# A change to a kernel

A Trainium2 kernel in Tile. Each change is traced through the code before it is run; then its result is given, and at the end why.

## The inputs

The reference program's inputs, by name, type and shape:

~~~text
L0_attn_x: float32 [2, 4096, 256]
L0_attn_sin: float32 [1024, 16]
L0_attn_cos: float32 [1024, 16]
L0_attn_decay: float32 [16, 2, 1]
L0_attn_Wq: float32 [256, 256]
L0_attn_Wv: float32 [256, 256]
L0_attn_Wo: float32 [256, 256]
L0_attn_Wg: float32 [256, 256]
L0_attn_ln_g: float32 [256]
L0_attn_ln_b: float32 [256]
L0_ffn_gate_W: float32 [256, 8]
L0_ffn_W1: float32 [8, 256, 512]
L0_ffn_b1: float32 [8, 512]
L0_ffn_W2: float32 [8, 512, 256]
L0_ffn_b2: float32 [8, 256]
~~~

## The kernel

This version passes the check below.

~~~python
from contextlib import ExitStack
import concourse.bass as bass
import concourse.tile as tile
from concourse import mybir
from concourse.bass import ds, ts
from concourse.masks import make_identity
from concourse._compat import with_exitstack
FP = mybir.dt.float32
I32 = mybir.dt.int32
AF = mybir.ActivationFunctionType
ALU = mybir.AluOpType
AX = mybir.AxisListType
P = 128
TB = 512
NT = TB // P
SL = 256
EPS = 1e-5
FEW = 5
LAG = 1
ENG = mybir.EngineType
IN_ORDER = {ENG.PE, ENG.DVE, ENG.Activation, ENG.SP}
SYNC = mybir.DependencyInfo(mybir.DependencyClass.Sync, mybir.DependencyReason.DATA)
GROUPS = (13, 3)
@with_exitstack
def kernel_body(
    ctx: ExitStack,
    tc: tile.TileContext,
    x: bass.AP,
    decay: bass.AP,
    wqT: bass.AP,
    wvT: bass.AP,
    wgT: bass.AP,
    woT: bass.AP,
    ln_g: bass.AP,
    ln_b: bass.AP,
    gate_w: bass.AP,
    w1: bass.AP,
    b1: bass.AP,
    w2: bass.AP,
    b2: bass.AP,
    out: bass.AP,
):
    nc = tc.nc
    B, L, D = x.shape
    H = decay.shape[0]
    E, _, F = w1.shape
    NC = D // P
    NF = F // P
    NB = B * L // TB
    BPS = L // TB
    DH = D // H
    assert sum(GROUPS) == NB
    xb = x.rearrange("b (n t p) d -> (b n) p t d", t=NT, p=P)
    ob = out.rearrange("b (n t p) d -> (b n) p t d", t=NT, p=P)
    const = ctx.enter_context(tc.tile_pool(name="const", bufs=1))
    ctx.enter_context(tc.manual_schedule(engines=IN_ORDER))
    work = ctx.enter_context(tc.tile_pool(name="work", bufs=2))
    small = ctx.enter_context(tc.tile_pool(name="small", bufs=2))
    slot = ctx.enter_context(tc.tile_pool(name="slot", bufs=2))
    ROW = D + 8
    KEPT = NC * F + D + NF + 1
    dram = ctx.enter_context(tc.tile_pool(name="dram", bufs=1, space=bass.MemoryType.DRAM))
    ps_a = ctx.enter_context(tc.tile_pool(name="ps_a", bufs=3, space=bass.MemoryType.PSUM))
    ps_y = ctx.enter_context(tc.tile_pool(name="ps_y", bufs=2, space=bass.MemoryType.PSUM))
    ps_s = ctx.enter_context(tc.tile_pool(name="ps_s", bufs=3, space=bass.MemoryType.PSUM))
    lam_col = const.tile([P, NC], FP, tag="lam_col", name="lam_col")
    x_tiles = {}
    def load_x(i):
        t = work.tile([P, NT, D], FP, tag="x", name=f"x_{i}", bufs=3)
        nc.sync.dma_start(out=t, in_=xb[i])
        x_tiles[i] = t
    def load_square(name, w):
        t = const.tile([P, NC, D], FP, tag=name, name=name)
        nc.scalar.dma_start(out=t, in_=w.rearrange("(c p) o -> p c o", p=P))
        return t
    load_x(0)
    lam_row = const.tile([1, H], FP, tag="lam_row", name="lam_row")
    nc.scalar.dma_start(out=lam_row, in_=decay[:, 1, :].rearrange("h x -> x h"))
    wv_sb = load_square("wv_sb", wvT)
    wg_sb = load_square("wg_sb", wgT)
    wq_sb = load_square("wq_sb", wqT)
    lng_sb = const.tile([P, NC], FP, tag="lng", name="lng_sb")
    nc.scalar.dma_start(out=lng_sb, in_=ln_g)
    lnb_sb = const.tile([P, NC], FP, tag="lnb", name="lnb_sb")
    nc.scalar.dma_start(out=lnb_sb, in_=ln_b)
    wo_sb = load_square("wo_sb", woT)
    gw_sb = const.tile([P, NC, E], FP, tag="gw", name="gw_sb")
    nc.scalar.dma_start(out=gw_sb, in_=gate_w.rearrange("(c p) e -> p c e", p=P))
    ident = const.tile([P, P], FP, tag="ident", name="ident")
    make_identity(nc, ident)
    ones = const.tile([P, P], FP, tag="ones", name="ones")
    nc.vector.memset(ones, 1.0)
    tri = const.tile([P, P], FP, tag="tri", name="tri")
    nc.gpsimd.affine_select(
        out=tri, in_=ones, compare_op=ALU.is_gt, fill=0.0, base=0,
        pattern=[[1, P]], channel_multiplier=-1,
    )
    half_neg = const.tile([P, NT, 1], FP, tag="half_neg", name="half_neg")
    nc.vector.memset(half_neg, -0.5)
    rank_sb = const.tile([P, NT, E], FP, tag="rank", name="rank_sb")
    for e in range(E):
        nc.vector.memset(rank_sb[:, :, e : e + 1], float(E - e))
    load_x(1)
    load_x(2)
    kept = const.tile([P, E, KEPT], FP, tag="kept", name="kept")
    w2_sb = const.tile([P, E, NF, D], FP, tag="w2_sb", name="w2_sb")
    for e in range(E):
        nc.vector.memset(kept[:, e, KEPT - 1 :], float(E - e))
    def keep(e, after):
        dma = nc.sync.dma_start(
            out=w2_sb[:, e, :, :], in_=w2[e].rearrange("(c p) d -> p c d", p=P)
        )
        if after is not None:
            tc.add_manual_dep(dma.ins, after, SYNC, reason="not all at once")
        at = 0
        for src, n in (
            (w1[e].rearrange("(c p) f -> p c f", p=P), NC),
            (b2[e : e + 1].partition_broadcast(P), 1),
            (b1[:, ts(e, NF)].unsqueeze(1), 1),
        ):
            size = n * src.shape[-1]
            nc.sync.dma_start(
                out=kept[:, e, at : at + size].rearrange("p (c f) -> p c f", c=n), in_=src
            )
            at += size
    nc.vector.tensor_scalar_mul(lng_sb, lng_sb, 0.5)
    nc.vector.tensor_scalar_mul(lnb_sb, lnb_sb, 0.5)
    MAXS = 21
    m_tab = const.tile([1, MAXS, E], FP, tag="m_tab", name="m_tab")
    nc.gpsimd.iota(m_tab, [[1, MAXS], [0, E]], base=0, channel_multiplier=0,
                   allow_small_or_imprecise_dtypes=True)
    e_tab = const.tile([1, MAXS, E], FP, tag="e_tab", name="e_tab")
    nc.gpsimd.iota(e_tab, [[0, MAXS], [1, E]], base=0, channel_multiplier=0,
                   allow_small_or_imprecise_dtypes=True)
    m_rows = const.tile([1, 4, E], FP, tag="m_rows", name="m_rows")
    nc.vector.tensor_scalar_mul(m_rows, m_tab[:, :4, :], float(SL))
    NONE = 2 * TB * max(GROUPS)
    zeros = const.tile([P, 1, D], FP, tag="zeros", name="zeros")
    nc.gpsimd.memset(zeros, 0.0)
    none = const.tile([P, 2 * E - 1, ROW - D], FP, tag="none", name="none")
    nc.gpsimd.iota(none, [[P, 2 * E - 1], [0, ROW - D]], base=NONE, channel_multiplier=1,
                   allow_small_or_imprecise_dtypes=True)
    nc.gpsimd.memset(none[:, :, 1:2], 0.0)
    def put_none(rows, k, n):
        rows = rows.rearrange("(n p) d -> p n d", p=P)
        return (
            nc.gpsimd.dma_start(out=rows[:, :, :D], in_=zeros.broadcast_to([P, n, D])),
            nc.gpsimd.dma_start(out=rows[:, :, D:], in_=none[:, k : k + n, :]),
        )
    no_rows = dram.tile([E * P, ROW], FP, tag="no_rows", name="no_rows")
    put_none(no_rows, 0, E)
    number = const.tile([P, NT, ROW - D], FP, tag="number", name="number")
    nc.gpsimd.iota(number, [[2 * P, NT], [0, ROW - D]], base=0, channel_multiplier=2,
                   allow_small_or_imprecise_dtypes=True)
    class Group:
        def __init__(self, k, n_blocks):
            self.k, self.n_blocks = k, n_blocks
            self.full = max(0, 4 * n_blocks - 7)
            self.rest = 8 * n_blocks + 7 - 2 * self.full
            assert self.rest <= MAXS
            self.cap = n_blocks * TB + P
            self.dump = E * self.cap
            rows = self.dump + (E - 1) * P
            self.xs = dram.tile([rows, ROW], FP, tag=f"xs_{k}", name=f"xs_{k}")
            self.ys = dram.tile(
                [NONE + (2 * E - 1) * P, D], FP, tag=f"ys_{k}", name=f"ys_{k}"
            )
            self.first = const.tile([P, E], FP, tag=f"first_{k}", name=f"first_{k}")
            nc.gpsimd.iota(self.first, [[self.cap, E]], base=0, channel_multiplier=0,
                           allow_small_or_imprecise_dtypes=True)
            self.base = self.first
            self.taken = const.tile([1, E], FP, tag=f"taken_{k}", name=f"taken_{k}")
            nc.vector.memset(self.taken, 0.0)
            self.filled = []
            self.stored = []
            self.dumps = const.tile([1, MAXS, 1], FP, tag=f"dumps_{k}", name=f"dumps_{k}")
            nc.vector.tensor_scalar(
                self.dumps, m_tab[:, :, 0:1], float(E - 1 - self.rest), 0.0, ALU.add, ALU.max
            )
            nc.vector.tensor_scalar(
                self.dumps, self.dumps, float(P), float(self.dump), ALU.mult, ALU.add
            )
            self.off = const.tile([1, MAXS, E], FP, tag=f"off_{k}", name=f"off_{k}")
            nc.vector.scalar_tensor_tensor(
                self.off, m_tab, float(P), self.dumps.broadcast_to([1, MAXS, E]),
                ALU.mult, ALU.subtract,
            )
        def put(self, dma):
            key = f"xs_{self.k}"
            tc.declare_no_dep(dma.ins, group=key, reason="rows of their own")
            tc.add_to_no_dep_group(key, dma.ins)
            self.filled.append(dma.ins.name)
        def put_none(self, row, e):
            self.put(nc.gpsimd.dma_start(out=self.xs[ds(row, P), :], in_=no_rows[ts(e, P), :]))
        def get(self, dma, writers):
            tc.add_to_no_dep_group(f"xs_{self.k}", dma.ins)
            for name in writers:
                tc.add_manual_dep(dma.ins, name, SYNC, reason="rows written before")
        def store(self, dma):
            key = f"ys_{self.k}"
            tc.declare_no_dep(dma.ins, group=key, reason="rows of their own")
            tc.add_to_no_dep_group(key, dma.ins)
            self.stored.append(dma.ins.name)
    groups = [Group(k, n) for k, n in enumerate(GROUPS)]
    for gr in groups:
        for dma in put_none(gr.xs[gr.dump :, :], E, E - 1):
            gr.put(dma)
    place = {}
    for gr in groups:
        for j in range(gr.n_blocks):
            place[len(place)] = (gr, j)
    def rstd_of(var, name):
        n = var.shape[1]
        r = small.tile([P, n, 1], FP, tag="rstd", name=f"rstd_{name}", bufs=4)
        nc.vector.tensor_scalar_add(r, var, EPS)
        nc.gpsimd.tensor_tensor(r, r, half_neg[:, :n, :], ALU.pow)
        return r
    def row_stats(src, name):
        mv = small.tile([P, NT, 2], FP, tag="mv", name=f"mv_{name}")
        for t in range(NT):
            st = small.tile([P, 6], FP, tag="bnst", name=f"bnst_{name}_{t}", bufs=4)
            nc.vector.bn_stats(st, src(t))
            nc.vector.bn_aggr(mv[:, t, :], st)
        return mv
    def normalise(dst, src, mv, r, name):
        less = small.tile([P, 2, 1], FP, tag="less2", name=f"less_{name}")
        nc.vector.scalar_tensor_tensor(
            less, mv[:, 2:, 0:1], -1.0, r[:, 2:, :], ALU.mult, ALU.mult
        )
        for t in range(2):
            nc.vector.tensor_scalar(
                dst[:, t, :], src(t), mv[:, t, 0:1], r[:, t, :], ALU.subtract, ALU.mult
            )
        for t in range(2, NT):
            nc.scalar.activation(
                dst[:, t, :], src(t), AF.Identity, bias=less[:, t - 2, :], scale=r[:, t, :]
            )
    def columns_of(src, dst, name):
        for c in range(NC):
            pt = ps_a.tile([P, TB], FP, tag="pa", name=f"pt_{name}_{c}")
            for t in range(NT):
                nc.tensor.transpose(pt[:, ts(t, P)], src[:, t, ts(c, P)], ident)
            nc.scalar.copy(dst[:, c, :], pt)
    def project(w, xT, o, name):
        ps = ps_a.tile([P, TB], FP, tag="pa", name=name)
        for c in range(NC):
            last = nc.tensor.matmul(
                ps, w[:, c, ts(o, P)], xT[:, c, :], start=(c == 0), stop=(c == NC - 1)
            )
        projected[0] = last.ins.name
        return ps
    projected = [None]
    states = {}
    x1s = {}
    slots = []
    def attention(i):
        x_t = x_tiles.pop(i)
        xT = work.tile([P, NC, TB], FP, tag="xT", name=f"xT_{i}")
        columns_of(x_t, xT, f"x_{i}")
        yield
        state = work.tile([P, NC, TB], FP, tag="state", name=f"state_{i}")
        for o in range(NC):
            v_ps = project(wv_sb, xT, o, f"v_{i}_{o}")
            first = i % BPS == 0
            nc.vector.tensor_tensor_scan(
                state[:, o, :],
                lam_col[:, o : o + 1].broadcast_to([P, TB]),
                v_ps,
                0.0 if first else states[i - 1][:, o, TB - 1 : TB],
                ALU.mult,
                ALU.add,
            )
        states[i] = state
        yield
        gate = work.tile([P, NC, TB], FP, tag="gate", name=f"gate_{i}")
        for o in range(NC):
            g_ps = project(wg_sb, xT, o, f"g_{i}_{o}")
            nc.scalar.activation(gate[:, o, :], g_ps, AF.Tanh, scale=0.5)
            nc.vector.scalar_tensor_tensor(
                gate[:, o, :], gate[:, o, :], 1.0, g_ps, ALU.add, ALU.mult
            )
        yield
        y = work.tile([P, NC, TB], FP, tag="y", name=f"y_{i}", bufs=1)
        for o in range(NC):
            q_ps = project(wq_sb, xT, o, f"q_{i}_{o}")
            nc.vector.tensor_tensor(y[:, o, :], q_ps, state[:, o, :], ALU.mult)
        yield
        yn = work.tile([P, NT, D], FP, tag="y", name=f"yn_{i}", bufs=1)
        yt = []
        for t2 in range(NT // 2):
            pt = ps_y.tile([P, 2, D], FP, tag="py", name=f"yt_{i}_{t2}")
            for u in range(2):
                for c in range(NC):
                    nc.tensor.transpose(
                        pt[:, u, ts(c, P)], y[:, c, ts(2 * t2 + u, P)], ident
                    )
            yt.append(pt)
        mv = row_stats(lambda t: yt[t // 2][:, t % 2, :], f"y{i}")
        r = rstd_of(mv[:, :, 1:2], f"y{i}")
        yield
        normalise(yn, lambda t: yt[t // 2][:, t % 2, :], mv, r, f"y{i}")
        yield
        yg = work.tile([P, NC, TB], FP, tag="yg", name=f"yg_{i}", bufs=1)
        for c in range(NC):
            pt = ps_a.tile([P, TB], FP, tag="pa", name=f"yc_{i}_{c}")
            for t in range(NT):
                nc.tensor.transpose(pt[:, ts(t, P)], yn[:, t, ts(c, P)], ident)
            nc.scalar.activation(
                yg[:, c, :], pt, AF.Identity,
                bias=lnb_sb[:, c : c + 1], scale=lng_sb[:, c : c + 1],
            )
            nc.vector.tensor_tensor(yg[:, c, :], yg[:, c, :], gate[:, c, :], ALU.mult)
        yield
        rr = work.tile([P, NT, ROW], FP, tag="x1", name=f"x1_{i}", bufs=3)
        nc.vector.tensor_scalar_add(rr[:, :, D:], number, float(2 * TB * place[i][1]))
        for t2 in range(NT // 2):
            o_ps = ps_a.tile([P, 2, D], FP, tag="pa", name=f"ao_{i}_{t2}")
            for u in range(2):
                for c in range(NC):
                    nc.tensor.matmul(
                        o_ps[:, u, :], yg[:, c, ts(2 * t2 + u, P)], wo_sb[:, c, :],
                        start=(c == 0), stop=(c == NC - 1),
                    )
            nc.vector.tensor_tensor(
                rr[:, 2 * t2 : 2 * t2 + 2, :D], o_ps, x_t[:, 2 * t2 : 2 * t2 + 2, :], ALU.add
            )
        x1 = rr
        mv = row_stats(lambda t: rr[:, t, :D], f"a{i}")
        r = rstd_of(mv[:, :, 1:2], f"a{i}")
        yield
        normalise(x1[:, :, :D], lambda t: rr[:, t, :D], mv, r, f"a{i}")
        x1s[i] = x1
        yield
        x1T = work.tile([P, NC, TB], FP, tag="x1T", name=f"x1T_{i}", bufs=1)
        columns_of(x1, x1T, f"x1_{i}")
        yield
        lg_ps = ps_a.tile([P, NT, E], FP, tag="pa", name=f"lg_{i}")
        for t in range(NT):
            for c in range(NC):
                nc.tensor.matmul(
                    lg_ps[:, t, :], x1T[:, c, ts(t, P)], gw_sb[:, c, :],
                    start=(c == 0), stop=(c == NC - 1),
                )
        def stat(name):
            return small.tile([P, NT, 1], FP, tag=name, name=f"{name}_{i}")
        def row(name):
            return small.tile([P, NT, E], FP, tag=name, name=f"{name}_{i}")
        def wide(s):
            return s.broadcast_to([P, NT, E])
        m = stat("m")
        nc.vector.tensor_reduce(m, lg_ps, AX.X, ALU.max)
        g = row("g")
        nc.vector.tensor_tensor(g, lg_ps, wide(m), ALU.subtract)
        nc.scalar.activation(g, g, AF.Exp)
        den = stat("den")
        nc.vector.tensor_reduce(den, g, AX.X, ALU.add)
        nc.vector.reciprocal(den, den)
        nc.vector.tensor_tensor(g, g, wide(den), ALU.mult)
        def largest(src, name, hot):
            top = stat(f"top{name}")
            nc.vector.tensor_reduce(top, src, AX.X, ALU.max)
            eq = row(f"eq{name}")
            nc.vector.tensor_tensor(eq, src, wide(top), ALU.is_equal)
            nc.vector.tensor_tensor(eq, eq, rank_sb, ALU.mult)
            best = stat(f"best{name}")
            nc.vector.tensor_reduce(best, eq, AX.X, ALU.max)
            nc.vector.tensor_tensor(hot, eq, wide(best), ALU.is_equal)
            return top, best
        hot = small.tile([P, 2, NT, E], FP, tag="hot", name=f"hot_{i}")
        top1, first = largest(g, "1", hot[:, 0])
        nc.vector.tensor_copy(x1[:, :, D + 1 : D + 2], first)
        rest = row("rest")
        nc.vector.scalar_tensor_tensor(rest, hot[:, 0], -2.0, g, ALU.mult, ALU.add)
        top2, _ = largest(rest, "2", hot[:, 1])
        tot = stat("tot")
        nc.vector.tensor_tensor(tot, top1, top2, ALU.add)
        nc.vector.tensor_scalar_add(tot, tot, 1e-8)
        nc.vector.reciprocal(tot, tot)
        second = x1[:, :, D + 3 : D + 4]
        nc.vector.tensor_tensor(second, top2, tot, ALU.mult)
        nc.vector.tensor_tensor(top1, top1, tot, ALU.mult)
        nc.vector.tensor_tensor(x1[:, :, D + 2 : D + 3], top1, second, ALU.subtract)
        gr, j = place[i]
        taken = row("took")
        nc.vector.tensor_tensor(taken, hot[:, 0], hot[:, 1], ALU.add)
        upto = small.tile([P, NT + 1, E], FP, tag="upto", name=f"upto_{i}")
        nc.vector.memset(upto[:, 0, :], 0.0)
        for t in range(NT):
            nc.vector.tensor_tensor(upto[:, t + 1, :], upto[:, t, :], taken[:, t, :], ALU.add)
        yield
        n_ps = ps_a.tile([P, NT + 1, E], FP, tag="pa", name=f"n_{i}")
        nc.tensor.matmul(n_ps, ones, upto, start=True, stop=False)
        nc.tensor.matmul(n_ps[:, :NT, :], tri, taken, start=False, stop=True)
        at = row("at")
        nc.vector.tensor_tensor(
            at, n_ps[:, :NT, :], gr.base.unsqueeze(1).broadcast_to([P, NT, E]), ALU.add
        )
        base = small.tile([P, E], FP, tag=f"base", name=f"base_{i}")
        nc.vector.tensor_tensor(base, n_ps[:, NT, :], gr.base, ALU.add)
        gr.base = base
        nc.vector.tensor_tensor(
            hot, hot, at.unsqueeze(1).broadcast_to([P, 2, NT, E]), ALU.mult
        )
        pos = small.tile([P, 2, NT, 1], I32, tag="pos", name=f"pos_{i}", bufs=3)
        with nc.allow_low_precision(reason="row numbers are whole and below 2 ** 24"):
            for k in range(2):
                nc.vector.tensor_reduce(pos[:, k], hot[:, k], AX.X, ALU.add)
        for t in range(NT):
            for k in range(2):
                gr.put(nc.gpsimd.indirect_dma_start(
                    out=gr.xs,
                    out_offset=bass.IndirectOffsetOnAxis(ap=pos[:, k, t, :], axis=0),
                    in_=x1s[i][:, t, :],
                    in_offset=None,
                ))
        schedule(gr, j)
        yield
    def schedule(gr, j):
        n = max(0, 4 * (j + 1) - 7) - max(0, 4 * j - 7)
        plan_slots(gr, f"{gr.k}_{j}", n, False)
        if j == gr.n_blocks - 1:
            ends = small.tile([1, E], I32, tag="s_ends", name=f"ends_{gr.k}")
            nc.vector.tensor_copy(ends, gr.base[:1, :])
            for e in range(E):
                row = nc.values_load(
                    ends[:, e : e + 1], engines=[ENG.Pool],
                    min_val=e * gr.cap, max_val=(e + 1) * gr.cap - P,
                )
                gr.put_none(row, e)
            plan_slots(gr, f"{gr.k}_rest", gr.rest, True)
    def plan_slots(gr, name, n, rest):
        if n == 0:
            return
        size = P if rest else SL
        def vec(tag, dtype=FP):
            return small.tile([1, E], dtype, tag=f"s_{tag}", name=f"{tag}_{name}")
        def tab(tag):
            return small.tile([1, MAXS, E], FP, tag=f"s_{tag}", name=f"{tag}_{name}")[:, :n, :]
        def wide(v):
            return v.unsqueeze(1).broadcast_to([1, n, E])
        rows = vec("rows", I32)
        nc.vector.scalar_tensor_tensor(
            rows, gr.base[:1, :], float(size - 1 if rest else 0), gr.first[:1, :],
            ALU.add, ALU.subtract,
        )
        full = vec("full", I32)
        nc.vector.tensor_single_scalar(
            full, rows, size.bit_length() - 1, ALU.logical_shift_right
        )
        if rest:
            nc.vector.tensor_scalar_mul(gr.taken, gr.taken, float(SL // P))
        free = vec("free")
        nc.vector.tensor_tensor(free, full, gr.taken, ALU.subtract)
        upto = vec("upto")
        nc.vector.tensor_tensor_scan(upto, ones[:1, :E], free, 0.0, ALU.mult, ALU.add)
        below = vec("below")
        nc.vector.tensor_tensor(below, upto, free, ALU.subtract)
        got = tab("got")
        nc.vector.tensor_tensor(got, wide(below), m_tab[:, :n, :], ALU.is_le)
        past = tab("past")
        nc.vector.tensor_tensor(past, wide(upto), m_tab[:, :n, :], ALU.is_le)
        nc.vector.tensor_tensor(got, got, past, ALU.subtract)
        row = vec("row")
        nc.vector.tensor_tensor(row, gr.taken, below, ALU.subtract)
        nc.vector.scalar_tensor_tensor(
            row, row, float(size), gr.first[:1, :], ALU.mult, ALU.add
        )
        if not rest:
            took = vec("take")
            nc.vector.tensor_reduce(took, got.rearrange("x m e -> x e m"), AX.X, ALU.add)
            nc.vector.tensor_tensor(gr.taken, gr.taken, took, ALU.add)
        off = gr.off if rest else m_rows
        nc.vector.tensor_tensor(past, wide(row), off[:, :n, :], ALU.add)
        nc.vector.tensor_tensor(past, past, got, ALU.mult)
        at = small.tile([1, MAXS, 1], FP, tag="s_at", name=f"at_{name}")[:, :n, :]
        nc.vector.tensor_reduce(at, past, AX.X, ALU.add)
        plan = small.tile([1, 2, MAXS, 1], I32, tag="s_plan", name=f"plan_{name}", bufs=5)
        if rest:
            nc.vector.tensor_tensor(plan[:, 0, :n, :], at, gr.dumps[:, :n, :], ALU.add)
        else:
            nc.vector.tensor_copy(plan[:, 0, :n, :], at)
        nc.vector.tensor_tensor(got, got, e_tab[:, :n, :], ALU.mult)
        with nc.allow_low_precision(reason="expert numbers"):
            nc.vector.tensor_reduce(plan[:, 1, :n, :], got, AX.X, ALU.add)
        for m in range(n):
            slots.append((gr, f"{name}_{m}", plan, m, size, gr.filled))
        gr.filled = []
    def load_slot(s):
        gr, name, plan, m, size, writers = s
        row = nc.values_load(
            plan[0:1, 0, m, :], engines=[ENG.SP],
            min_val=0, max_val=gr.dump + (E - 1) * P - size,
        )
        xg = slot.tile([P, SL // P, ROW], FP, tag="xg", name=f"xg_{name}", bufs=4)
        xg = xg[:, : size // P, :]
        gr.get(
            nc.sync.dma_start(
                out=xg, in_=gr.xs[ds(row, size), :].rearrange("(p t) d -> p t d", p=P),
            ),
            writers,
        )
        return gr, name, plan, m, size, xg
    def slot_columns(s):
        gr, name, plan, m, size, xg = s
        xgT = slot.tile([P, NC, SL], FP, tag="xgT", name=f"xgT_{name}")[:, :, :size]
        pt = ps_s.tile([P, NC, SL], FP, tag="ps", name=f"xt_{name}")[:, :, :size]
        for c in range(NC):
            for t in range(size // P):
                nc.tensor.transpose(pt[:, c, ts(t, P)], xg[:, t, ts(c, P)], ident)
        nc.vector.tensor_copy(xgT, pt)
        e = nc.values_load(
            plan[0:1, 1, m, :], engines=[ENG.Activation], min_val=0, max_val=E - 1
        )
        w1_t = slot.tile([P, 1, NC * F], FP, tag="w1", name=f"w1_{name}")
        nc.scalar.copy(w1_t, kept[:, ds(e, 1), : NC * F])
        wb = slot.tile([P, 1, KEPT - NC * F], FP, tag="wb", name=f"wb_{name}", bufs=3)
        nc.scalar.copy(wb, kept[:, ds(e, 1), NC * F :])
        w1_t = w1_t[:, 0, :].rearrange("p (c f) -> p c f", c=NC)
        return gr, name, plan, m, size, xg, xgT, w1_t, wb[:, 0, :]
    def slot_first(s):
        gr, name, plan, m, size, xg, xgT, w1_t, wb = s
        b1_t = wb[:, D : D + NF]
        hT = slot.tile([P, NF, SL], FP, tag="hT", name=f"hT_{name}")[:, :, :size]
        per = TB // size
        for f0 in range(0, NF, per):
            ph = ps_s.tile([P, per, size], FP, tag="ps", name=f"ph_{name}_{f0}")
            for u in range(per):
                for c in range(NC):
                    nc.tensor.matmul(
                        ph[:, u, :], w1_t[:, c, ts(f0 + u, P)], xgT[:, c, :],
                        start=(c == 0), stop=(c == NC - 1),
                    )
            for u in range(per):
                f = f0 + u
                nc.scalar.activation(
                    hT[:, f, :], ph[:, u, :], AF.Relu, bias=b1_t[:, f : f + 1]
                )
        return gr, name, plan, m, size, xg, hT, wb
    def slot_second(s):
        gr, name, plan, m, size, xg, hT, wb = s
        n_t = size // P
        b2_t = wb[:, :D].unsqueeze(1)
        e = nc.values_load(plan[0:1, 1, m, :], engines=[ENG.PE], min_val=0, max_val=E - 1)
        y = slot.tile([P, SL // P, D], FP, tag="ysl", name=f"ysl_{name}", bufs=4)[:, :n_t, :]
        po = ps_s.tile([P, SL // P, D], FP, tag="ps", name=f"po_{name}")[:, :n_t, :]
        for t in range(n_t):
            for f in range(NF):
                nc.tensor.matmul(
                    po[:, t, :], hT[:, f, ts(t, P)], w2_sb[:, ds(e, 1), f, :],
                    start=(f == 0), stop=(f == NF - 1),
                )
        first = slot.tile([P, SL // P, 1], FP, tag="first", name=f"first_{name}")[:, :n_t, :]
        nc.vector.tensor_tensor(
            first, xg[:, :, D + 1 : D + 2],
            wb[:, D + NF :].unsqueeze(1).broadcast_to([P, n_t, 1]), ALU.is_equal,
        )
        to = slot.tile([P, SL // P, 1], I32, tag="to", name=f"to_{name}", bufs=4)[:, :n_t, :]
        nc.vector.tensor_tensor(to, first, xg[:, :, D : D + 1], ALU.add)
        nc.vector.tensor_tensor(first, first, xg[:, :, D + 2 : D + 3], ALU.mult)
        nc.vector.tensor_tensor(first, first, xg[:, :, D + 3 : D + 4], ALU.add)
        nc.vector.tensor_tensor(y, po, b2_t.broadcast_to([P, n_t, D]), ALU.add)
        for t in range(n_t):
            nc.vector.scalar_tensor_tensor(
                y[:, t, :], y[:, t, :], first[:, t, :], xg[:, t, :D], ALU.mult, ALU.add
            )
        return gr, size, to, y
    def store_slot(s):
        gr, size, to, y = s
        for t in range(size // P):
            gr.store(nc.gpsimd.indirect_dma_start(
                out=gr.ys,
                out_offset=bass.IndirectOffsetOnAxis(ap=to[:, t, :], axis=0),
                in_=y[:, t, :],
                in_offset=None,
            ))
        left[gr.k] -= size // P
        if left[gr.k] == 0:
            to_load.extend((i, h) for i in place if place[i][0] is gr for h in range(HT))
    HT = NT // 2
    def load_sum(i, h):
        gr, j = place[i]
        y2 = work.tile([P, HT, 2, D], FP, tag="y2", name=f"y2_{i}_{h}", bufs=3)
        dma = nc.sync.dma_start(
            out=y2,
            in_=gr.ys[ts(2 * j + h, TB), :].rearrange("(t p k) d -> p t k d", t=HT, p=P),
        )
        for name in gr.stored:
            tc.add_manual_dep(dma.ins, name, SYNC, reason="rows stored before")
        to_weigh.extend((i, h, t, y2) for t in range(HT))
    def weigh(i, h, t, y2):
        if t == 0:
            stats[i, h] = small.tile([P, HT, 2], FP, tag="mvf", name=f"mvf_{i}_{h}")
        z = y2[:, t, 0, :]
        nc.vector.tensor_tensor(z, z, y2[:, t, 1, :], ALU.add)
        st = small.tile([P, 6], FP, tag="bnst", name=f"bnst_f{i}_{h}_{t}", bufs=4)
        nc.vector.bn_stats(st, z)
        nc.vector.bn_aggr(stats[i, h][:, t, :], st)
        if t == HT - 1:
            to_scale.append((i, h, y2))
    def scale_of(i, h, y2):
        r = rstd_of(stats[i, h][:, :, 1:2], f"f{i}_{h}")
        to_end.append((i, h, y2, r))
    def end(i, h, y2, r):
        less = small.tile([P, HT, 1], FP, tag="less", name=f"less_{i}_{h}")
        nc.vector.scalar_tensor_tensor(
            less, stats[i, h][:, :, 0:1], -1.0, r, ALU.mult, ALU.mult
        )
        for t in range(HT):
            z = y2[:, t, 0, :]
            nc.scalar.activation(z, z, AF.Identity, bias=less[:, t, :], scale=r[:, t, :])
        nc.scalar.dma_start(out=ob[i][:, ts(h, HT), :], in_=y2[:, :, 0, :])
    loaded, turned, hidden, out_of = [], [], [], []
    to_load, to_weigh, to_scale, to_end = [], [], [], []
    stats = {}
    left = {gr.k: 2 * gr.full + gr.rest for gr in groups}
    turn = [0]
    debt = [0.0]
    def load_ahead():
        while slots and len(loaded) + len(turned) < 3:
            loaded.append(load_slot(slots.pop(0)))
    def turn_ahead():
        if loaded and not turned:
            turned.append(slot_columns(loaded.pop(0)))
    def combining():
        return to_load or to_weigh or to_scale or to_end
    def some_combining(n):
        for _ in range(n):
            if to_end:
                end(*to_end.pop(0))
            if to_scale:
                scale_of(*to_scale.pop(0))
            if to_load and len(to_weigh) <= HT:
                load_sum(*to_load.pop(0))
            elif to_weigh:
                weigh(*to_weigh.pop(0))
    def half():
        turn[0] ^= 1
        done, size = 0, P
        if turn[0] or not hidden:
            load_ahead()
            turn_ahead()
            if turned:
                size = done = turned[0][4]
                hidden.append(slot_first(turned.pop(0)))
        if not done and (len(hidden) == 2 or (hidden and not turned and not slots)):
            size = done = hidden[0][4]
            out_of.append(slot_second(hidden.pop(0)))
        elif out_of:
            store_slot(out_of.pop(0))
        load_ahead()
        turn_ahead()
        todo = 3 * len(to_load) + len(to_weigh)
        debt[0] += todo * size / (P * max(1, 2 * sum(left.values()) - 8))
        some_combining(int(debt[0]))
        debt[0] -= int(debt[0])
        return done
    steps = {i: attention(i) for i in range(NB)}
    next(steps[0])
    lam_ch = const.tile([1, H, DH], FP, tag="lam_ch", name="lam_ch")
    nc.vector.tensor_copy(lam_ch, lam_row.unsqueeze(2).broadcast_to([1, H, DH]))
    lam_flat = lam_ch.rearrange("x h d -> x (h d)")
    lam_ps = ps_a.tile([P, TB], FP, tag="pa", name="lam_ps")
    for c in range(NC):
        nc.tensor.transpose(lam_ps[:, c : c + 1], lam_flat[:, ts(c, P)], ident[:1, :1])
    nc.vector.tensor_copy(lam_col, lam_ps[:, :NC])
    to_keep = list(range(E))
    for i in range(NB + 2):
        now = sum(s[4] for s in slots + loaded) + sum(s[4] for s in turned)
        now = 2 * min(5 * SL, now - SL * LAG * (i > FEW))
        def fill(n):
            nonlocal now
            if to_keep:
                keep(to_keep.pop(0), projected[0])
            load_ahead()
            for _ in range(n):
                done = 0
                while now > 0 and done < SL:
                    size = half() or SL
                    done += size
                    now -= size
        older, old, new, after = (
            steps[j] if 0 <= j < NB else iter(()) for j in (i - 2, i - 1, i, i + 1)
        )
        next(old, None)
        next(new, None)
        next(older, None)
        next(old, None)
        fill(1 if i > FEW else 0)
        next(new, None)
        next(old, None)
        next(older, None)
        fill(1)
        next(new, None)
        fill(1)
        next(old, None)
        if 0 < i < NB - 2:
            load_x(i + 2)
        next(after, None)
        fill(1)
        next(old, None)
        fill(1)
        next(older, None)
        fill(10)
    while half() or out_of:
        pass
    while combining():
        some_combining(1)
def kernel(**inputs):
    import numpy as _np
    import concourse.bacc as _bacc
    import concourse.tile as _tile
    from concourse import mybir as _mybir
    from concourse.bass_utils import run_bass_kernel_spmd as _run
    a = {name[3:]: _np.asarray(v) for name, v in inputs.items()}
    def columns(v):
        return v.reshape(-1, P).T
    laid = {
        "x": a["attn_x"],
        "decay": a["attn_decay"],
        "wqT": a["attn_Wq"].T,
        "wvT": a["attn_Wv"].T,
        "wgT": a["attn_Wg"].T,
        "woT": a["attn_Wo"].T,
        "ln_g": columns(a["attn_ln_g"]),
        "ln_b": columns(a["attn_ln_b"]),
        "gate_w": a["ffn_gate_W"],
        "w1": a["ffn_W1"],
        "b1": columns(a["ffn_b1"]),
        "w2": a["ffn_W2"],
        "b2": a["ffn_b2"],
    }
    nc = _bacc.Bacc("TRN2", target_bir_lowering=False, num_devices=1)
    arrays, args = {}, []
    for name, v in laid.items():
        v = _np.ascontiguousarray(v)
        arrays[f"in_{name}_dram"] = v
        args.append(nc.dram_tensor(f"in_{name}_dram", v.shape, _mybir.dt.from_np(v.dtype), kind="ExternalInput").ap())
    args.append(nc.dram_tensor("out_0_dram", laid["x"].shape, _mybir.dt.float32, kind="ExternalOutput").ap())
    with _tile.TileContext(nc) as tc:
        kernel_body(tc, *args)
    r = _run(nc, [arrays], core_ids=[0])
    return r.results[0]["out_0_dram"]
~~~

## The check

Each version is built for the chip and then run in the instruction-level simulator with its race detector on. The run must end, and the outputs must be finite and agree with the reference within bounds. A version can fail by a data race, a semaphore race, a deadlock, NaN or inf, wrong values, a read of memory that it has not written, or a refusal by the build. The simulator fills memory that was never written with NaN and refuses most reads of bytes that still belong to an earlier tile. Tile gives a tile its slot at its first write; tiles of one tag take their slots in the order in which the code first writes them, while other ready work may be reordered; a deadlock over slots is found when the kernel is built.

## Change 1, to the kernel above

~~~diff
--- before.py
+++ after.py
@@ -211,7 +211,7 @@
             place[len(place)] = (gr, j)
     def rstd_of(var, name):
         n = var.shape[1]
-        r = small.tile([P, n, 1], FP, tag="rstd", name=f"rstd_{name}", bufs=4)
+        r = small.tile([P, n, 1], FP, tag="rstd", name=f"rstd_{name}", bufs=6)
         nc.vector.tensor_scalar_add(r, var, EPS)
         nc.gpsimd.tensor_tensor(r, r, half_neg[:, :n, :], ALU.pow)
         return r
@@ -255,7 +255,7 @@
     slots = []
     def attention(i):
         x_t = x_tiles.pop(i)
-        xT = work.tile([P, NC, TB], FP, tag="xT", name=f"xT_{i}")
+        xT = work.tile([P, NC, TB], FP, tag="xT", name=f"xT_{i}", bufs=1)
         columns_of(x_t, xT, f"x_{i}")
         yield
         state = work.tile([P, NC, TB], FP, tag="state", name=f"state_{i}")
@@ -549,19 +549,21 @@
                     po[:, t, :], hT[:, f, ts(t, P)], w2_sb[:, ds(e, 1), f, :],
                     start=(f == 0), stop=(f == NF - 1),
                 )
-        first = slot.tile([P, SL // P, 1], FP, tag="first", name=f"first_{name}")[:, :n_t, :]
-        nc.vector.tensor_tensor(
-            first, xg[:, :, D + 1 : D + 2],
-            wb[:, D + NF :].unsqueeze(1).broadcast_to([P, n_t, 1]), ALU.is_equal,
-        )
+        weight = slot.tile([P, SL // P, 1], FP, tag="weight", name=f"weight_{name}")[:, :n_t, :]
         to = slot.tile([P, SL // P, 1], I32, tag="to", name=f"to_{name}", bufs=4)[:, :n_t, :]
-        nc.vector.tensor_tensor(to, first, xg[:, :, D : D + 1], ALU.add)
-        nc.vector.tensor_tensor(first, first, xg[:, :, D + 2 : D + 3], ALU.mult)
-        nc.vector.tensor_tensor(first, first, xg[:, :, D + 3 : D + 4], ALU.add)
+        mine = wb[:, D + NF :]
+        nc.vector.scalar_tensor_tensor(
+            to, xg[:, :, D + 1 : D + 2], mine, xg[:, :, D : D + 1], ALU.is_equal, ALU.add
+        )
+        nc.vector.scalar_tensor_tensor(
+            weight, xg[:, :, D + 1 : D + 2], mine, xg[:, :, D + 2 : D + 3],
+            ALU.is_equal, ALU.mult,
+        )
+        nc.vector.tensor_tensor(weight, weight, xg[:, :, D + 3 : D + 4], ALU.add)
         nc.vector.tensor_tensor(y, po, b2_t.broadcast_to([P, n_t, D]), ALU.add)
         for t in range(n_t):
             nc.vector.scalar_tensor_tensor(
-                y[:, t, :], y[:, t, :], first[:, t, :], xg[:, t, :D], ALU.mult, ALU.add
+                y[:, t, :], y[:, t, :], weight[:, t, :], xg[:, t, :D], ALU.mult, ALU.add
             )
         return gr, size, to, y
     def store_slot(s):
@@ -577,9 +579,12 @@
         if left[gr.k] == 0:
             to_load.extend((i, h) for i in place if place[i][0] is gr for h in range(HT))
     HT = NT // 2
+    HELD = 4
+    held = [0]
     def load_sum(i, h):
         gr, j = place[i]
-        y2 = work.tile([P, HT, 2, D], FP, tag="y2", name=f"y2_{i}_{h}", bufs=3)
+        y2 = work.tile([P, HT, 2, D], FP, tag="y2", name=f"y2_{i}_{h}", bufs=HELD)
+        held[0] += 1
         dma = nc.sync.dma_start(
             out=y2,
             in_=gr.ys[ts(2 * j + h, TB), :].rearrange("(t p k) d -> p t k d", t=HT, p=P),
@@ -589,7 +594,7 @@
         to_weigh.extend((i, h, t, y2) for t in range(HT))
     def weigh(i, h, t, y2):
         if t == 0:
-            stats[i, h] = small.tile([P, HT, 2], FP, tag="mvf", name=f"mvf_{i}_{h}")
+            stats[i, h] = small.tile([P, HT, 2], FP, tag="mvf", name=f"mvf_{i}_{h}", bufs=HELD + 1)
         z = y2[:, t, 0, :]
         nc.vector.tensor_tensor(z, z, y2[:, t, 1, :], ALU.add)
         st = small.tile([P, 6], FP, tag="bnst", name=f"bnst_f{i}_{h}_{t}", bufs=4)
@@ -609,6 +614,7 @@
             z = y2[:, t, 0, :]
             nc.scalar.activation(z, z, AF.Identity, bias=less[:, t, :], scale=r[:, t, :])
         nc.scalar.dma_start(out=ob[i][:, ts(h, HT), :], in_=y2[:, :, 0, :])
+        held[0] -= 1
     loaded, turned, hidden, out_of = [], [], [], []
     to_load, to_weigh, to_scale, to_end = [], [], [], []
     stats = {}
@@ -624,15 +630,15 @@
     def combining():
         return to_load or to_weigh or to_scale or to_end
     def some_combining(n):
+        while to_end:
+            end(*to_end.pop(0))
         for _ in range(n):
-            if to_end:
-                end(*to_end.pop(0))
-            if to_scale:
-                scale_of(*to_scale.pop(0))
-            if to_load and len(to_weigh) <= HT:
+            if to_load and len(to_weigh) <= HT and held[0] < HELD:
                 load_sum(*to_load.pop(0))
             elif to_weigh:
                 weigh(*to_weigh.pop(0))
+        while to_scale:
+            scale_of(*to_scale.pop(0))
     def half():
         turn[0] ^= 1
         done, size = 0, P
~~~

### Trace

1. The diff in order.
   - `rstd` in `small`: `bufs` 4 to 6.
   - `xT` in `work`: 2 to 1.
   - `slot_second`: tag `first` gives way to tag `weight`. `to` and `weight` now come from `scalar_tensor_tensor` with scalar `mine`, a column of `wb`.
   - `load_sum`: tag `y2` 3 to `HELD` = 4, counter `held`.
   - `weigh`: tag `mvf` 2 to 5.
   - `end`: `held[0] -= 1`.
   - `some_combining`: ends are drained first, loads gated by `held`, scales drained last.
   - No PSUM pool, DRAM index or explicit semaphore changes.

2. `xT` with one slot. Does any read of `xT_i` follow the first write of `xT_{i+1}` in program order? That could deadlock the in-order queues. The segments of `attention` are s0 `columns_of`, s1 v, s2 gate, s3 q, s4 transposes and stats, s5 `normalise`, and so on.
   - First trip, i=0: s0 of block 0 ran in `next(steps[0])`. The loop runs s1, s2, s3 of block 0, then `next(after)` runs s0 of block 1.
   - Middle trip, i=7: `new` gets three calls (s1 to s3), the last read being `project(wq_sb, xT, o, ...)`. Then `next(after, None)` writes `xT_8`.
   - Last, i=15: `after` is empty.
   The ACT copy into `xT_{i+1}` waits only on PE matmuls already queued. PE's transposes for block i+1 read `x_t` and stand after q_i on the same queue. Their three `ps_a` slots are freed by earlier DVE and ACT readers. One slot suffices.

3. `slot_second` operands. `wb` has width `KEPT - NC*F` = D+NF+1, so `wb[:, D + NF :]` is [P,1], a legal pointer scalar in fp32. The Trainium skill, on DVE scalar operands, describes exactly a `[P, 1]` value per partition broadcast along the free dimension. The tensor inputs are `xg[:, :, D+1:D+2]` and `xg[:, :, D:D+1]`, both [P,n_t,1], matching `to`. All are in SBUF starting at partition 0, so no quadrants differ.

4. Values. Old: `to = (xg[D+1] == wb) + xg[D]`. New: op0 `is_equal` with `mine`, then `add` of `xg[D]`, the same. Old weight: eq * xg[D+2] + xg[D+3]. New: `is_equal`, `mult`, then `tensor_tensor` add of D+3, the same. For padding rows column D+1 is 0 from `memset(none[:, :, 1:2], 0.0)`, while `mine` is E-e ≥ 1, so eq is 0 and the rows still go at or above `NONE`. An int32 output of `scalar_tensor_tensor` already occurs in `rows = vec("rows", I32)`, and the sums are whole numbers below 2^24.

5. First writes and lifetimes in `slot_second`. `weight` is written whole by the second `scalar_tensor_tensor`, before the in-place add and the loop read `weight[:, t, :]`. No use of the old slot tile `first` remains; `first` inside `attention` is another local. `wb` is filled by `nc.scalar.copy(wb, ...)` in `slot_columns` and last read by the b2 add, as before. `weight` has two slots and all its readers are DVE instructions in the same call, so DVE never waits on something later. `to` still has four slots and is read by the Pool stores.

6. `y2` slots. Could a fifth load come before any `end`? `held[0] < HELD` admits loads at 0 to 3. The decrement follows `nc.scalar.dma_start(out=ob[i]...)`, so every load that reuses a slot stands after the output DMA that frees it. Loads, weighs, scales and ends are all FIFO lists, so slots free in the order they were taken. SP waits for an ACT DMA emitted earlier; that closes it.

7. Host loops by hand. Take n=18 with 6 loads pending and held=0.
   - load (to_weigh 2), load (4), weigh (3), weigh (2, scale 1), load (4), weigh, weigh (2, scale 2), load (held 4, to_weigh 4), four weighs (scale 4), then idle turns.
   - `while to_scale` emits four scales; the next call emits four ends and held returns to 0.
   In the tail `while combining(): some_combining(1)`, if held is 4 with nothing to weigh, then `to_end` is non-empty and drains next. If all three later lists are empty, held is 0 and a load is allowed. It terminates.

8. `rstd`. Scales now come in bursts: do they exceed six slots before a reader? Ends drain at the start of each call, so at most 4 scale tiles are unread. An attention `rstd` is live from s4 to s5 or s7 to s8 of `old`, never both, and `older` holds none. Peak is 5. Under strict rotation, six scales between s7 and s8 would matter: `fill(1)` makes at most two `half` calls. While attention still runs, group 1 has up to 31 units left, so debt gives about 78*256/(128*54) ≈ 2.9 loop turns a call, and a `scale_of` needs a load and two weighs, about three turns. That is one or two scales per call, well short of six.

9. `mvf`: first written by `bn_aggr` at t=0 and last read in `end`; at most 4 live against 5 slots. `less` has two slots and up to four ends in a burst. The third DVE write waits for ACT's activations of the first end, already queued, whose inputs come from earlier DVE and Pool work. No cycle. Pool may reorder, but `pow` depends only on the DVE add before it.

10. Space. The printed input shapes give D=256, E=8, F=512. In bytes per partition, small tiles padded to 32:
   - const: 15904 + kept 41120 + w2 32768 = 89792.
   - work: x 12288, xT 4096, state 8192, gate 8192, y 4096, yg 4096, x1 12672, x1T 4096, y2 16384 = 74112.
   - slot: 8448 + 4096 + 8192 + 3168 + 8192 + 8192 + 192 = 40480.
   - small: about 8000.
   The total is 212384 against about 212,800, leaving about 400. The diff's growth is -4096 + 4096 + 64 + 96 = 160, and `weight` replaces `first` evenly. It fits, narrowly.

11. DRAM ordering. `load_sum` still adds the manual dependencies on all of `gr.stored`, and `to_load` fills only once `left` is 0, after the last `gr.store`. The out DMA reads `y2` after the ACT activations through tracked dependencies.

12. Weighing. No fault was found. The riskiest new access is the single `xT` slot rewritten by s0 of block i+1, closed by `next(after, None)` standing after the third `next(new, None)`. Next come the burst of scales, closed by `held[0] < HELD` with six `rstd` slots, and the margin of about 400 bytes. The forecast is that the version will pass.

Verdict before the run: it passes the check (chance of passing: 90 in 100).

### Result

The version passed the check.

## Why change 1 passed

A near version deadlocked:

~~~text
DeadlockException: Deadlock detected!
Tile y2_14_1_12113 (needed by I-12114, InstDMACopy from kernel.py::585) is waiting for a slot of tag 'y2' of pool 'work' (bufs=3); all of that tag's slots are held by y2_13_0_12089, y2_13_1_12091, y2_14_0_12102.
Tile mvf_14_0_12115 (needed by I-12119, InstBNStatsAggregate from kernel.py::599) is waiting for a slot of tag 'mvf' of pool 'small' (bufs=2); all of that tag's slots are held by mvf_13_0_12093, mvf_13_1_12104.
If the tiles on a line above must be live at the same time, raise bufs= for their tag or give some of them another tag.
  line 741, in kernel: with _tile.TileContext(nc) as tc:
~~~

From that version to this one:

~~~diff
--- before.py
+++ after.py
@@ -212,5 +212,5 @@
     def rstd_of(var, name):
         n = var.shape[1]
-        r = small.tile([P, n, 1], FP, tag="rstd", name=f"rstd_{name}", bufs=4)
+        r = small.tile([P, n, 1], FP, tag="rstd", name=f"rstd_{name}", bufs=6)
         nc.vector.tensor_scalar_add(r, var, EPS)
         nc.gpsimd.tensor_tensor(r, r, half_neg[:, :n, :], ALU.pow)
@@ -256,5 +256,5 @@
     def attention(i):
         x_t = x_tiles.pop(i)
-        xT = work.tile([P, NC, TB], FP, tag="xT", name=f"xT_{i}")
+        xT = work.tile([P, NC, TB], FP, tag="xT", name=f"xT_{i}", bufs=1)
         columns_of(x_t, xT, f"x_{i}")
         yield
@@ -580,7 +580,10 @@
             to_load.extend((i, h) for i in place if place[i][0] is gr for h in range(HT))
     HT = NT // 2
+    HELD = 4
+    held = [0]
     def load_sum(i, h):
         gr, j = place[i]
-        y2 = work.tile([P, HT, 2, D], FP, tag="y2", name=f"y2_{i}_{h}", bufs=3)
+        y2 = work.tile([P, HT, 2, D], FP, tag="y2", name=f"y2_{i}_{h}", bufs=HELD)
+        held[0] += 1
         dma = nc.sync.dma_start(
             out=y2,
@@ -592,5 +595,5 @@
     def weigh(i, h, t, y2):
         if t == 0:
-            stats[i, h] = small.tile([P, HT, 2], FP, tag="mvf", name=f"mvf_{i}_{h}")
+            stats[i, h] = small.tile([P, HT, 2], FP, tag="mvf", name=f"mvf_{i}_{h}", bufs=HELD + 1)
         z = y2[:, t, 0, :]
         nc.vector.tensor_tensor(z, z, y2[:, t, 1, :], ALU.add)
@@ -612,4 +615,5 @@
             nc.scalar.activation(z, z, AF.Identity, bias=less[:, t, :], scale=r[:, t, :])
         nc.scalar.dma_start(out=ob[i][:, ts(h, HT), :], in_=y2[:, :, 0, :])
+        held[0] -= 1
     loaded, turned, hidden, out_of = [], [], [], []
     to_load, to_weigh, to_scale, to_end = [], [], [], []
@@ -630,5 +634,5 @@
             end(*to_end.pop(0))
         for _ in range(n):
-            if to_load and len(to_weigh) <= HT:
+            if to_load and len(to_weigh) <= HT and held[0] < HELD:
                 load_sum(*to_load.pop(0))
             elif to_weigh:
~~~

The riskiest place is one long `some_combining` call. When group 1's `left` reaches 0, six halves are pending, `todo` is 18 and the divisor is 1, so a P-sized step gives about 18 turns. `while to_end` runs before the turns and `while to_scale` after them, so nothing loaded in the call can be released inside it.

The near version had no `held` test. Its turns load 13_0 and 13_1, weigh both of 13_0, load 14_0, weigh both of 13_1, then load 14_1: a fourth `y2` against three slots. The weigh of 14_0 then needs a third `mvf` against two. The message names exactly these tiles. DVE, in order, stops at that `bn_aggr`, while the `rstd` and `less` instructions that would release `mvf_13_0` come later on DVE. The `y2` wait is circular too: later weighs need that load and stand before the scales.

Here `held[0] < HELD` stops loading at four, `y2` has four slots and `mvf` five. The next call drains the ends, and each lowers `held` after its output DMA. The rule comes from the code (`manual_schedule`) and the message. In the original kernel, `if to_end` and `if to_scale` inside the turn loop protected the smaller pools.

On a chip. No chip run of this version is shown, and a pass in the simulator leaves that open.

The trace in hindsight. Steps 6, 7 and 9 decided it: loads gated at four, the 18-turn run, and at most four live `mvf` against five. Step 7's sequence recounts to 12 working turns, and its first eight are the near version's path to the deadlock. Step 8's 78*256/(128*54) is 2.89; between s7 and s8 of block 15 no slot of group 1 is planned yet, so 31 is exact there. Step 10 took D, E and F from the printed input shapes; with them its 8000 for `small` and 212384 total recount. The pass settles that the build has space and accepts the int32 output of the new `scalar_tensor_tensor`, and that one `xT` slot does not deadlock.

To carry over. When releases are moved out of a loop that allocates tiles on in-order engines, count the most tiles of each tag that one call can first write before any release is emitted, using the longest call, here the tail one. Check that a gate on loads and the `bufs` of every dependent tag cover that count.
